# A change to a kernel

A Trainium2 kernel in raw Bass. Each change is traced through the code before it is run; then its result is given, and at the end why.

## The inputs

From the reference program:

~~~python
kernel_name = 'mk_lm_tower_d1_tok_ids2048_r4_e46c6d'
~~~

The reference program's inputs, by name, type and shape:

~~~text
x: int32 [16, 256]
L0_tok_emb_table: float32 [128, 512]
L0_tok_norm_weight: float32 [512]
L0_tok_proj_weight: float32 [512, 512]
L0_attn_Wq: float32 [512, 512]
L0_attn_Wk: float32 [512, 512]
L0_attn_Wv: float32 [512, 512]
L0_attn_Wo: float32 [512, 512]
L0_attn_gamma: float32 [32]
L0_attn_beta: float32 [32]
L0_ffn_SU_ug: float32 [512]
L0_ffn_SU_dp: float32 [2048]
L0_ffn_Wscale_ug: float32 [4096]
L0_ffn_Wscale_dp: float32 [512]
L0_ffn_W_up: float32 [2048, 512]
L0_ffn_W_gate: float32 [2048, 512]
L0_ffn_W_down: float32 [512, 2048]
~~~

## The kernel

This version passes the check below. Parts that the changes do not touch are left out, as marked.

~~~python
from contextlib import ExitStack
import concourse.bass as bass
from concourse import mybir
ALU = mybir.AluOpType
ACT = mybir.ActivationFunctionType
AX = mybir.AxisListType
F32 = mybir.dt.float32
F16 = mybir.dt.float16
I32 = mybir.dt.int32
U32 = mybir.dt.uint32
P = 128
SLOTS = 32
W_TOP = 2.0 ** 12
V_TOP = 2.0 ** 10
A_TOP = 2.0 ** 10
TINY = 1e-30
EXPONENT = 0x7F800000
EARLY = 8
UNITS_IN_SLOT = (1, 1, 2, 1, 1, 1, 2, 1, 1, 1, 2, 1, 1, 1, 2, 1, 1, 1, 1, 1) + (0,) * 12
DOWN_MIX_AT = (18, 19, 20, 21, 22, 23, 24, 25, 26, 27, 28, 29, 30, 31, 34, 35)
SUMS_AT = (4, 8, 12, 15)
O_FLIP_AT = (5, 9, 13, 17)
ROWS_AT = (17, 19, 21, 23)
WO_AT = (18, 20, 22, 24)
X_LOW_AT = (20, 22, 24, 26)
X_FLIP_AT = (21, 23, 25, 27)
X_MIX_AT = (23, 25, 27, 29)
def units_of_slot(s):
    first = EARLY + sum(UNITS_IN_SLOT[:s])
    return list(range(first, first + UNITS_IN_SLOT[s]))
NORM_FROM = 15
BOUND_AT = 24
def down_turns(p):
    return [p] if p < 16 else []
def down_evicts(p):
    return [p - 1] if 1 <= p < 17 else []
def tower(nc, x, emb, norm_w, proj_w, wq, wk, wv, wo, gamma, beta, su_ug, su_dp, wsc_ug, wsc_dp,
          w_up, w_gate, w_down, c_square, c_half, c_column, out):
    VOCAB, D = emb.shape
    BATCH, SEQ = x.shape
    DH = gamma.shape[0]
    H = D // DH
    INTER = w_up.shape[0]
    DC = D // P
    FT = INTER // P
    T = 512
    NB = BATCH * SEQ // T
    QUADS = H // 4
    GROUPS = 2 * INTER // 512
    UNITS = GROUPS * DC
    D_UNITS = FT
    PARAMS = 8 * 16
    assert VOCAB == P and SEQ == 256 and D == 512 and DH == 32 and FT == 16 and T == 2 * SEQ
    x_rows = x.rearrange("(n s) t -> n (s t)", s=2)
    x_cols = x.rearrange("(n s) (c p) -> n p (s c)", s=2, p=P)
    out_rows = out.rearrange("(n s) (c p) d -> n (s c) p d", s=2, p=P)
    def rows(v, n):
        return v.rearrange("(a n) -> a n", a=1).broadcast_to([P, n])
    def in_rows(v):
        return v.rearrange("(c p) -> c p", p=P)
    ctx = ExitStack()
    with ctx:
        def sb(name, shape, dt=F32):
            return ctx.enter_context(nc.sbuf_tensor(name, shape, dt))
        def sem(name):
            return ctx.enter_context(nc.semaphore(name))
        h_table = nc.dram_tensor("h_table", [VOCAB, D], F32, kind="Internal").ap()
        wgu = sb("wgu", [P, GROUPS, 2, DC, 512], F16)
        wd = sb("wd", [P, DC, 2, FT, P], F16)
        att = sb("att", [P, 2, H, P], F16)
        val = sb("val", [P, 2, H, DH + 1], F16)
        wo_t = sb("wo_t", [P, 2, DC, D], F16)
        c16 = sb("c16", [P, 640], F16)
        ident16, cum0, cum1 = c16[:, 0:128], c16[:, 128:384], c16[:, 384:512]
        iota_row = c16[:, 512:640]
        hada16 = sb("hada16", [P, P], F16)
        su_b = sb("su_b", [P, D])
        ccol = sb("ccol", [P, 3])
        eps_col, iota_col = ccol[:, 0:2], ccol[:, 2:3]
        hid = sb("hid", [P, 2, FT, T], F16)
        xT = sb("xT", [P, 2, DC, T], F16)
        h1 = sb("h1", [P, 2, 4, D])
        oT = sb("oT", [P, 2, QUADS, T], F16)
        prod = sb("prod", [P, 2, T])
        x_mid = prod[:, 0, :]
        xn16 = prod[:, 1, :].bitcast(F16)
        p16 = sb("p16", [P, 2, 4, T], F16)
        onehot = p16[:, 1, 3, :].rearrange("p (c v) -> p c v", c=4)
        cnt = sb("cnt", [P, T])
        onehotT = sb("onehotT", [P, T], F16)
        ids_b = sb("ids_b", [P, T], I32)
        ids_c = sb("ids_c", [P, 4], I32)
        ids_f = sb("ids_f", [P, 4])
        wide = sb("wide", [P, D])
        sg = sb("sg", [P, T])
        x16 = sg[:, :].bitcast(F16).rearrange("p (l d) -> p l d", l=2)
        a32 = sb("a32", [P, T])
        h_row = sb("h_row", [P, D])
        o_out = [a32, a32, a32, h_row]
        o16 = h_row[:, :].bitcast(F16).rearrange("p (l d) -> p l d", l=2)
        zr = sb("zr", [P, 4, 4])
        bn = sb("bn", [P, 6])
# ... lines 103 to 113 left out
        def words(v):
            return v.bitcast(F32)
        HID = [words(hid[:, i // 2, 8 * (i % 2):8 * (i % 2) + 8, :].rearrange("p a b -> p (a b)")) for i in range(4)]
        GU = [words(wgu[:, n, :, :, :].rearrange("p a b c -> p (a b c)")) for n in range(GROUPS)]
        WD = [words(wd[:, i, :, :, :].rearrange("p a b c -> p (a b c)")) for i in range(DC)]
        OT, XT = [words(t[:, :, :, :].rearrange("p a b c -> p (a b c)")) for t in (oT, xT)]
# ... lines 120 to 144 left out
        banks = [ctx.enter_context(nc.psum_tensor(f"bank{i}", [P, 512], F32)) for i in range(8)]
        GATE, UP = banks[0:2], banks[2:4]
        Y = banks[0:4]
        PICK = banks[4:6]
        COUNT = banks[7]
        HEADS = [banks[6 + i][:, 0:8 * (DH + 1)].rearrange("p (i d) -> p i d", d=DH + 1) for i in range(2)]
        WOUT = banks[6:8]
        TURN = banks[0:4]
        GATE0, UP0, D_TURN, D_HADA = banks[0], banks[1], banks[2], banks[3]
        SUMS = banks[3]
        TURN_SMALL, VT, PROJ, QKV, SCORE = banks[4:6], banks[6], banks[7], [banks[7], banks[6], banks[5]], banks[4:8]
        names = """c_land e_land p_land w_land0 w_land1 w_land2 w_land3 par_land h_stored
        gu_land0 gu_land1 gu_land2 gu_land3 gu_land4 gu_land5 gu_land6 gu_land7
        ids_land idc_land hrow_land stored
        dve_step pool_step
        emb_ss emb_n t_ready t_copied vt_ready vt_copied proj_ready tok_ready x1_ready qk_ready v_ready
        prm_ready prm_copied hada16_ready
        feat_ready score_ready a_sq a_hi a_lo v_hi v_lo wo_hi wo_lo wo_scale wo_sum
        wv_sq wv_ss wv_diag wo_sq pow_asked pow_given qk_turned qk_copied
        gu_ss gu_rn gu_pow gu_diag turned w_hi w_lo
        n_land0 n_land1 n_land2 n_land3 d_ss d_mix d_diag e_ready e_sum e_pow sc_ready
        d_turned d_copied d_hada d_hi d_lo
        onehotT_ready onehot_ready count_ready count_copied picked p_done ph_done pl_done
        heads_ready den_done rden_done o_done oh_done ol_done o_flipped oT_done
        wo_ready h1_done bn_done mv_done ve_done rstd_done xs_done xa_done xm_done xh_done xl_done
        flip_ready xc_done xhada_ready xThi_done xT_done
        gate_ready up_ready silu_done a_done ah_done al_done y_ready y_done y_last_done""".split()
        S = {n: sem(n) for n in names}
        def column(n):
            return 4 * (n // 2) + FT * (n % 2)
        ctx.enter_context(nc.allow_non_contiguous_dma(reason="short columns"))
        block = ctx.enter_context(nc.Block())
        @block.sync
        def _(sp):
            def quarters(w):
                return w.rearrange("(c p) d -> p c d", p=P)
            nc.sync.dma_start(late[:, 1536:1792], c_square).then_inc(S["c_land"], 16)
            nc.sync.dma_start(emb_s, emb).then_inc(S["e_land"], 16)
            nc.sync.dma_start(nw_b, rows(norm_w, D)).then_inc(S["e_land"], 16)
            nc.sync.dma_start(small_raw[0], quarters(proj_w)).then_inc(S["p_land"], 16)
            for i, w in enumerate((wq, wk, wv, wo)):
                nc.sync.dma_start(small_raw[1 + i], quarters(w)).then_inc(S[f"w_land{i}"], 16)
            nc.sync.dma_start(ids_b[:, :], x_rows[0:1, :].broadcast_to([P, T])).then_inc(S["ids_land"], 16)
            nc.sync.dma_start(ids_c[:, :], x_cols[0, :, :]).then_inc(S["idc_land"], 16)
            def gu_load(n):
                w, g = (w_up if n % 2 else w_gate), n // 2
                nc.sync.dma_start(raw[n].rearrange("p (a b) -> p a b", a=4), quarters(w[512 * g:512 * g + 512, :]))\
                    .then_inc(S[f"gu_land{n}"], 16)
            for n in range(6):
                gu_load(n)
            sp.wait_ge(S["x1_ready"], 1)
            sp.wait_ge(S["h_stored"], 16)
            gu_load(6)
            sp.wait_ge(S["v_ready"], 1)
            sp.wait_ge(S["feat_ready"], 1)
            gu_load(7)
            def norm_load(dt, turned):
                sp.wait_ge(S["turned"], turned)
                nc.sync.dma_start(norm_raw[dt], w_down[dt * P:(dt + 1) * P, :]).then_inc(S[f"n_land{dt}"], 16)
            norm_load(3, 4)
            norm_load(2, 16)
            norm_load(0, 20)
            norm_load(1, 24)
            def load_ids_rows(n):
                sp.wait_ge(S["c_land"], 16)
                sp.wait_ge(S["onehotT_ready"], n)
                nc.sync.dma_start(ids_b[:, :], x_rows[bass.ds(n, 1), :].broadcast_to([P, T])).then_inc(S["ids_land"], 16)
            def load_ids_columns(n):
                sp.wait_ge(S["c_land"], 16)
                sp.wait_ge(S["hrow_land"], 64 * n)
                nc.sync.dma_start(ids_c[:, :], x_cols[bass.ds(n, 1), :, :].rearrange("a p c -> (a p) c"))\
                    .then_inc(S["idc_land"], 16)
            def block_io(b, n):
                for m in range(4):
                    if n is not None and m == 2:
                        load_ids_rows(n)
                    if n is not None and m == 3:
                        load_ids_columns(n)
                    sp.wait_ge(S["c_land"], 16)
                    if m < 3:
                        sp.wait_ge(S["y_done"], 3 * b + m + 1)
                    else:
                        sp.wait_ge(S["y_last_done"], b + 1)
                    nc.sync.dma_start(out_rows[bass.ds(b, 1), m, :, :].rearrange("a p d -> (a p) d"), o_out[m][:, :])\
                        .then_inc(S["stored"], 16)
            load_ids_rows(1)
            load_ids_columns(1)
            with sp.Fori(0, NB - 2) as b:
                block_io(b, b + 2)
            block_io(NB - 2, None)
            block_io(NB - 1, None)
            sp.wait_ge(S["stored"], 16 * 4 * NB)
            sp.wait_ge(S["h_stored"], 16)
        @block.gpsimd
        def _(pool):
            steps = [0]
            def link(ins):
                steps[0] += 1
                ins.then_inc(S["pool_step"], 1)
                pool.wait_ge(S["pool_step"], steps[0])
            link(nc.gpsimd.memset(mhalf[:, :], -0.5))
            def power(dst, src):
                return nc.gpsimd.tensor_tensor(dst, src, mhalf[:, 0:src.shape[1]], ALU.pow)
            def gu_power(n):
                c = slice(column(n), column(n) + 4)
                pool.wait_ge(S["gu_rn"], n + 1)
                power(rn[:, c], ss[:, c]).then_inc(S["gu_pow"], 1)
            pool.wait_ge(S["pow_asked"], 1)
            power(stat[:, 1:2], stat[:, 0:1]).then_inc(S["pow_given"], 1)
            pool.wait_ge(S["pow_asked"], 2)
            power(stat[:, 3:4], stat[:, 2:3]).then_inc(S["pow_given"], 1)
            pool.wait_ge(S["pow_asked"], 3)
            power(stat[:, 5:6], stat[:, 4:5]).then_inc(S["pow_given"], 1)
            pool.wait_ge(S["wv_ss"], 1)
            power(vn[:, 4:8], vn[:, 0:4]).then_inc(S["wv_diag"], 1)
            pool.wait_ge(S["wo_scale"], 2)
            power(red[:, 3:4], red[:, 2:3]).then_inc(S["wo_scale"], 1)
            gu_power(0)
            gu_power(1)
            pool.wait_ge(S["pow_asked"], 4)
            power(stat[:, 96:128], stat[:, 64:96]).then_inc(S["pow_given"], 1)
            gu_power(2)
            def prepare(u):
                n = u // 4 + 3
                if u % 4 == 3 and n < GROUPS:
                    gu_power(n)
            for u in range(EARLY):
                prepare(u)
            def product(n, h):
                if h < H:
                    pool.wait_ge(S["ph_done"], H * n + h + 1)
                    nc.gpsimd.tensor_tensor(p16[:, 1, h % 4, :], prod[:, h % 2, :], p16[:, 0, h % 4, :], ALU.subtract)\
                        .then_inc(S["pl_done"], 1)
            def attend(n, s):
                if s in SUMS_AT:
                    q = SUMS_AT.index(s)
                    pool.wait_ge(S["oh_done"], QUADS * n + q + 1)
                    nc.gpsimd.tensor_tensor(o16[:, 1, :], wide[:, :], o16[:, 0, :], ALU.subtract)\
                        .then_inc(S["ol_done"], 1)
                if s in ROWS_AT:
                    m = ROWS_AT.index(s)
                    pool.wait_ge(S["h_stored"], 16)
                    pool.wait_ge(S["o_flipped"], QUADS * n + QUADS)
                    pool.wait_ge(S["h1_done"], 4 * n + m)
                    nc.gpsimd.indirect_dma_start(h_row[:, :], None, h_table,
                                                 bass.IndirectOffsetOnAxis(ids_c[:, m:m + 1].bitcast(U32), axis=0))\
                        .then_inc(S["hrow_land"], 16)
                if s in WO_AT:
                    m = WO_AT.index(s)
                    pool.wait_ge(S["ve_done"], 4 * n + m + 1)
                    power(rstd[:, m:m + 1], ve[:, m:m + 1]).then_inc(S["rstd_done"], 1)
            def feed(b, s):
                if s < FT:
                    pool.wait_ge(S["ah_done"], FT * b + s + 1)
                    if isinstance(b, int) and b == 0 and s == 8:
                        pool.wait_ge(S["d_turned"], D_UNITS)
                    nc.gpsimd.tensor_tensor(hid[:, 1, s, :], a32[:, :], hid[:, 0, s, :], ALU.subtract)\
                        .then_inc(S["al_done"], 1)
            for s in range(SLOTS):
# ... lines 304 to 307 left out
                if s == BOUND_AT + 1:
                    pool.wait_ge(S["e_ready"], 2)
                    power(red[:, 8:10], red[:, 6:8]).then_inc(S["e_pow"], 1)
            def pair(b, s):
                if s:
                    product(b + 1, s)
                feed(b, s)
                if s == 0:
                    product(b + 1, s)
                attend(b + 1, s)
# ... lines 318 to 327 left out
        def _(dve):
            steps = [0]
            def link(ins):
                steps[0] += 1
                ins.then_inc(S["dve_step"], 1)
                dve.wait_ge(S["dve_step"], steps[0])
            def power_of_two(dst, src):
                return nc.vector.tensor_scalar(dst.bitcast(U32), src.bitcast(U32), EXPONENT, None, ALU.bitwise_and)
            def butterfly(t, v):
                nc.vector.tensor_tensor(t[:, :, 0, :], v[:, :, 0, :], v[:, :, 1, :], ALU.add)
                return nc.vector.tensor_tensor(t[:, :, 1, :], v[:, :, 0, :], v[:, :, 1, :], ALU.subtract)
            def halves(v, b):
                return v.rearrange("p (q a b) -> p q a b", a=2, b=b)
            def gu_norm(n):
                c = slice(column(n), column(n) + 4)
                dve.wait_ge(S["gu_ss"], 4 * n + 4)
                nc.vector.tensor_scalar(ss[:, c], ss[:, c], TINY, None, ALU.max).then_inc(S["gu_rn"], 1)
            def gu_scale(n):
                c = slice(column(n), column(n) + 4)
# ... lines 347 to 357 left out
            def unit(u):
                dve.wait_ge(S["w_hi"], u + 1)
                nc.vector.tensor_tensor(wgu[:, u // 4, 1, u % 4, :], TURN[u % 4][:, :], wgu[:, u // 4, 0, u % 4, :],
                                        ALU.subtract).then_inc(S["w_lo"], 1)
            def prepare(u):
                n = u // 4 + 3
                if u % 4 == 3 and n < GROUPS:
                    gu_norm(n)
                n = u // 4 + 2
                if u % 4 == 2 and n < GROUPS:
                    gu_scale(n)
# ... lines 369 to 384 left out
            def down_unit(v):
                dve.wait_ge(S["d_hi"], v + 1)
                w = wd[:, v // 4, :, 4 * (v % 4):4 * (v % 4) + 4, :].rearrange("p l f d -> p l (f d)")
                nc.vector.scalar_tensor_tensor(w[:, 1, :], D_HADA[:, :], s_w, w[:, 0, :], ALU.mult, ALU.subtract)\
                    .then_inc(S["d_lo"], 1)
            def down_bound(step):
# ... lines 391 to 409 left out
                elif step == 1:
                    dve.wait_ge(S["e_sum"], 1)
                    nc.vector.tensor_scalar(red[:, 6:8], SUMS[:, 0:2], TINY, None, ALU.max).then_inc(S["e_ready"], 1)
                else:
                    dve.wait_ge(S["e_pow"], 1)
# ... lines 415 to 421 left out
            def ids(n):
                dve.wait_ge(S["ids_land"], 16 * (n + 1))
                dve.wait_ge(S["picked"], H * n)
                nc.vector.tensor_scalar(onehotT[:, :], ids_b[:, :], iota_col, None, ALU.is_equal)\
                    .then_inc(S["onehotT_ready"], 1)
                dve.wait_ge(S["idc_land"], 16 * (n + 1))
                dve.wait_ge(S["onehot_ready"], 2 * n)
                nc.vector.tensor_copy(ids_f[:, :], ids_c[:, :]).then_inc(S["onehot_ready"], 1)
                dve.wait_ge(S["onehot_ready"], 2 * n + 1)
                dve.wait_ge(S["heads_ready"], QUADS * n)
                for c in range(4):
                    last = nc.vector.tensor_scalar(onehot[:, c, :], iota_row, ids_f[:, c:c + 1], None, ALU.is_equal)
# ... lines 434 to 447 left out
            dve.wait_ge(S["pow_given"], 2)
            nc.vector.tensor_scalar(h_tok, PROJ[:, :], stat[:, 3:4], None, ALU.mult).then_inc(S["tok_ready"], 1)
            dve.wait_ge(S["tok_ready"], 1)
            link(nc.vector.bn_stats(bn[:, :], h_tok))
            link(nc.vector.bn_aggr(mv[:, :], bn[:, :]))
            nc.vector.tensor_scalar(stat[:, 4:5], mv[:, 1:2], 1e-5, None, ALU.add).then_inc(S["pow_asked"], 1)
            dve.wait_ge(S["pow_given"], 3)
            nc.vector.tensor_scalar(x1, h_tok, mv[:, 0:1], stat[:, 5:6], ALU.subtract, ALU.mult).then_inc(S["x1_ready"], 1)
            dve.wait_ge(S["wv_sq"], 4)
            nc.vector.tensor_scalar(vn[:, 0:4], vn[:, 12:16], TINY, None, ALU.max).then_inc(S["wv_ss"], 1)
            dve.wait_ge(S["wv_diag"], 1)
            link(power_of_two(vn[:, 4:8], vn[:, 4:8]))
# ... lines 460 to 474 left out
            link(nc.vector.reciprocal(gl[:, 4:5], gl[:, 2:3]))
            nc.vector.tensor_scalar(k_o, gl[:, 4:5], 2.0 ** -15 / V_TOP, None, ALU.mult).then_inc(S["wo_scale"], 1)
            def heads(v, n=2 * H):
                return v.rearrange("p (h d) -> p h d", d=DH)
            def wide_row(v, n):
                return v.rearrange("p (a d) -> p a d", a=1).broadcast_to([P, n, DH])
            def per_head(v):
                return v.rearrange("p (h a) -> p h a", a=1).broadcast_to([P, 2 * H, DH])
# ... lines 483 to 504 left out
            def wo_low(k):
                dve.wait_ge(S["wo_hi"], k + 1)
                nc.vector.scalar_tensor_tensor(wo_t[:, 1, k, :], TURN_SMALL[k % 2][:, :], vn[:, k:k + 1], wo_t[:, 0, k, :],
                                               ALU.mult, ALU.subtract).then_inc(S["wo_lo"], 1)
# ... lines 509 to 529 left out
            def product(n, s):
                if s < H:
                    i = H * n + s
                    dve.wait_ge(S["picked"], i + 1)
                    if s == 0:
                        dve.wait_ge(S["count_copied"], n + 1)
                    if not (isinstance(n, int) and i < 2):
                        dve.wait_ge(S["pl_done"], i - 1)
                    nc.vector.tensor_tensor(prod[:, s % 2, :], PICK[s % 2][:, :], cnt[:, :], ALU.mult)\
                        .then_inc(S["p_done"], 1)
            def attend(n, s):
                if s in SUMS_AT:
                    i = QUADS * n + SUMS_AT.index(s)
                    dve.wait_ge(S["heads_ready"], i + 1)
                    for k in range(2):
                        z = HEADS[k][:, :, DH:DH + 1].rearrange("p (m h) a -> p m (h a)", m=2)
                        last = nc.vector.tensor_tensor(zr[:, 2 * k:2 * k + 2, :], z,
                                                       eps_col.rearrange("p (m a) -> p m a", a=1).broadcast_to([P, 2, 4]),
                                                       ALU.add)
                    last.then_inc(S["den_done"], 1)
                    dve.wait_ge(S["den_done"], i + 1)
                    nc.vector.reciprocal(zr[:, :, :], zr[:, :, :]).then_inc(S["rden_done"], 1)
                    dve.wait_ge(S["rden_done"], i + 1)
                    dve.wait_ge(S["ol_done"], i)
                    for k in range(2):
                        last = nc.vector.tensor_tensor(
                            wide[:, 256 * k:256 * k + 256].rearrange("p (i d) -> p i d", d=DH), HEADS[k][:, :, 0:DH],
                            zr[:, 2 * k:2 * k + 2, :].rearrange("p m (h a) -> p (m h) a", a=1).broadcast_to([P, 8, DH]),
                            ALU.mult)
                    last.then_inc(S["o_done"], 1)
                if s in X_LOW_AT:
                    m = X_LOW_AT.index(s)
                    i = 4 * n + m
                    dve.wait_ge(S["xh_done"], i + 1)
                    nc.vector.scalar_tensor_tensor(x16[:, 1, :], wide[:, :], rstd[:, m:m + 1], x16[:, 0, :],
                                                   ALU.mult, ALU.subtract).then_inc(S["xl_done"], 1)
                if s in X_MIX_AT:
                    m = X_MIX_AT.index(s)
                    i = 4 * n + m
                    dve.wait_ge(S["xThi_done"], i + 1)
                    c = slice(m * P, (m + 1) * P)
                    nc.vector.tensor_tensor(xT[:, 1, :, c], PICK[1][:, :].rearrange("p (k t) -> p k t", t=P), xT[:, 0, :, c],
                                            ALU.subtract).then_inc(S["xT_done"], 1)
                if s in WO_AT:
                    m = WO_AT.index(s)
                    i = 4 * n + m
                    dve.wait_ge(S["wo_ready"], i + 1)
                    dve.wait_ge(S["hrow_land"], 16 * (i + 1))
                    row = h1[:, bass.ds(n % 2, 1), m, :].rearrange("p a d -> p (a d)")
# ... lines 579 to 586 left out
                    dve.wait_ge(S["mv_done"], i + 1)
                    nc.vector.tensor_scalar(ve[:, m:m + 1], mv[:, 1:2], 1e-5, None, ALU.add).then_inc(S["ve_done"], 1)
                    dve.wait_ge(S["xl_done"], i)
                    dve.wait_ge(S["ol_done"], QUADS * n + QUADS)
                    nc.vector.scalar_tensor_tensor(wide[:, :], row, mv[:, 0:1], su_b[:, :], ALU.subtract, ALU.mult)\
                        .then_inc(S["xs_done"], 1)
# ... lines 593 to 595 left out
                    butterfly(halves(wide[:, :], 2 * P), halves(x_mid, 2 * P)).then_inc(S["xm_done"], 1)
            def feed(b, s, bank):
                if s < FT:
                    i = FT * b + s
                    dve.wait_ge(S["silu_done"], i + 1)
                    dve.wait_ge(S["up_ready"], i + 1)
                    if s:
                        dve.wait_ge(S["al_done"], i)
                    nc.vector.scalar_tensor_tensor(a32[:, :], bank[:, :], kap[:, s:s + 1], sg[:, :],
                                                   ALU.mult, ALU.mult).then_inc(S["a_done"], 1)
            def finish(b, m):
                i = 4 * b + m
                dve.wait_ge(S["y_ready"], i + 1)
                if m:
                    dve.wait_ge(S["stored"], 16 * i)
                nc.vector.scalar_tensor_tensor(o_out[m][:, :], Y[m][:, :], k_d,
                                               h1[:, bass.ds(b % 2, 1), m, :].rearrange("p a d -> p (a d)"),
                                               ALU.mult, ALU.add).then_inc(S["y_done" if m < 3 else "y_last_done"], 1)
            for s in range(SLOTS):
                product(0, s)
# ... lines 616 to 666 left out
        def _(act):
            squares = {}
            def square_sum(dst, src, name):
                if squares:
                    act.wait_ge(S[squares["last"]], squares[squares["last"]])
                squares[name] = squares.get(name, 0) + 1
                squares["last"] = name
                nc.scalar.activation(sg[:, :], src, ACT.Square, accum_out=dst).then_inc(S[name], 1)
            def copy(dst, src, **kw):
                return nc.scalar.activation(dst, src, ACT.Copy, **kw)
            def gu_squares(n, four=range(4)):
                act.wait_ge(S[f"gu_land{n}"], 16)
                for i in four:
                    square_sum(ss[:, column(n) + i:column(n) + i + 1], raw[n][:, 512 * i:512 * i + 512], "gu_ss")
            def down_squares(dt, i):
                act.wait_ge(S[f"n_land{dt}"], 16)
                square_sum(ssd[:, 4 * dt + i:4 * dt + i + 1], norm_raw[dt][:, 512 * i:512 * i + 512], "d_ss")
            def unit(u):
                act.wait_ge(S["turned"], u + 1)
                if u == 28:
                    act.wait_ge(S["a_lo"], 4)
                copy(wgu[:, u // 4, 0, u % 4, :], TURN[u % 4][:, :]).then_inc(S["w_hi"], 1)
            for dst, src in ((c16[:, :], c_half), (ccol[:, :], c_column), (gb[:, 0:DH], rows(gamma, DH)),
                             (gb[:, DH:2 * DH], rows(beta, DH)), (prm[0:16, :], in_rows(su_dp)),
# ... lines 691 to 695 left out
            def small_copy(u):
                act.wait_ge(S["t_ready"], u + 1)
                copy(small_t[u // 4][:, u % 4, :], TURN_SMALL[u % 2][:, :]).then_inc(S["t_copied"], 1)
            for u in range(4):
                small_copy(u)
                if u == 1:
                    act.wait_ge(S["vt_ready"], 1)
                    copy(xTf, VT[:, :]).then_inc(S["vt_copied"], 1)
            act.wait_ge(S["proj_ready"], 1)
            square_sum(stat[:, 11:12], PROJ[:, :], "emb_ss")
# ... lines 706 to 712 left out
            act.wait_ge(S["vt_ready"], 2)
            copy(xTf, VT[:, :]).then_inc(S["vt_copied"], 1)
            for u in range(12, 16):
                small_copy(u)
# ... lines 717 to 721 left out
            act.wait_ge(S["v_ready"], 1)
            copy(val[:, 0, :, 0:DH], QKV[2][:, :].rearrange("p (h d) -> p h d", d=DH), scale=V_TOP).then_inc(S["v_hi"], 1)
            unit(0)
            unit(1)
            def wo_high(k):
                if k == 0:
                    act.wait_ge(S["wo_scale"], 4)
                act.wait_ge(S["t_ready"], 17 + k)
                copy(wo_t[:, 0, k, :], TURN_SMALL[k % 2][:, :], scale=vn[:, k:k + 1]).then_inc(S["wo_hi"], 1)
            wo_high(0)
            wo_high(1)
# ... lines 733 to 739 left out
            for i in range(2):
                act.wait_ge(S["qk_turned"], i + 1)
                copy(qkT[:, 512 * i:512 * i + 512], banks[6 + i][:, :]).then_inc(S["qk_copied"], 1)
            gu_squares(3)
            act.wait_ge(S["score_ready"], 1)
# ... lines 745 to 747 left out
            for j in range(4):
                act.wait_ge(S["a_sq"], j + 1)
                copy(att_v[:, 0, j, :, :], sq[:, j, :].rearrange("p (q v) -> p q v", v=P), scale=32.0).then_inc(S["a_hi"], 1)
            unit(6)
            unit(7)
            gu_squares(4)
            def product(n, s):
                if s == 0:
                    act.wait_ge(S["count_ready"], n + 1)
                    act.wait_ge(S["p_done"], H * n)
                    copy(cnt[:, :], COUNT[:, :]).then_inc(S["count_copied"], 1)
                if s < H:
                    i = H * n + s
                    act.wait_ge(S["p_done"], i + 1)
                    if s % 4 == 0:
                        act.wait_ge(S["heads_ready"], QUADS * n + s // 4)
                    copy(p16[:, 0, s % 4, :], prod[:, s % 2, :]).then_inc(S["ph_done"], 1)
            def attend(n, s):
                if s in SUMS_AT:
                    q = SUMS_AT.index(s)
                    act.wait_ge(S["o_done"], QUADS * n + q + 1)
                    copy(o16[:, 0, :], wide[:, :]).then_inc(S["oh_done"], 1)
                if s in O_FLIP_AT:
                    q = O_FLIP_AT.index(s)
                    act.wait_ge(S["o_flipped"], QUADS * n + q + 1)
                    if q == 0:
                        act.wait_ge(S["wo_ready"], 4 * n)
                    copy(oT[:, :, q, :], banks[6][:, :].bitcast(F16).rearrange("p (l t) -> p l t", l=2))\
                        .then_inc(S["oT_done"], 1)
                if s in X_FLIP_AT:
                    m = X_FLIP_AT.index(s)
                    act.wait_ge(S["flip_ready"], 4 * n + m + 1)
                    act.wait_ge(S["xhada_ready"], 4 * n + m)
                    copy(xn16, PICK[0][:, :].bitcast(F16)).then_inc(S["xc_done"], 1)
                if s in X_MIX_AT:
                    m = X_MIX_AT.index(s)
                    act.wait_ge(S["xhada_ready"], 4 * n + m + 1)
                    if m == 0:
                        act.wait_ge(S["up_ready"], FT * n)
                    copy(xT[:, 0, :, m * P:(m + 1) * P], PICK[1][:, :].rearrange("p (k t) -> p k t", t=P))\
                        .then_inc(S["xThi_done"], 1)
            def x_high(n, s):
                if s - 1 in WO_AT:
                    m = WO_AT.index(s - 1)
                    act.wait_ge(S["xm_done"], 4 * n + m + 1)
                    act.wait_ge(S["rstd_done"], 4 * n + m + 1)
                    act.wait_ge(S["flip_ready"], 4 * n + m)
                    copy(x16[:, 0, :], wide[:, :], scale=rstd[:, m:m + 1]).then_inc(S["xh_done"], 1)
            def down_copy(v):
                act.wait_ge(S["d_turned"], v + 1)
                if v >= 2:
                    act.wait_ge(S["d_hada"], v - 1)
                copy(wt[:, v % 2, :], D_TURN[:, :]).then_inc(S["d_copied"], 1)
            def down_unit(v):
                act.wait_ge(S["d_hada"], v + 1)
                if v == 0:
                    act.wait_ge(S["e_ready"], 3)
                if v == 8:
                    act.wait_ge(S["d_mix"], 16)
                copy(wd[:, v // 4, 0, 4 * (v % 4):4 * (v % 4) + 4, :].rearrange("p f d -> p (f d)"), D_HADA[:, :], scale=s_w)\
                    .then_inc(S["d_hi"], 1)
            def feed(b, s, bank, between=()):
                if s < FT:
                    i = FT * b + s
                    act.wait_ge(S["gate_ready"], i + 1)
                    nc.scalar.activation(sg[:, :], bank[:, :], ACT.Silu, scale=sc[:, s:s + 1]).then_inc(S["silu_done"], 1)
            def feed_high(b, s):
                if s < FT:
                    act.wait_ge(S["a_done"], FT * b + s + 1)
                    if isinstance(b, int) and b == 0 and s == 8:
                        act.wait_ge(S["d_turned"], D_UNITS)
                    copy(hid[:, 0, s, :], a32[:, :]).then_inc(S["ah_done"], 1)
            for s in range(SLOTS):
                us = units_of_slot(s)
# ... lines 822 to 870 left out
        def _(pe):
            mm = nc.tensor.matmul
            def turn(bank, pieces, rights, done):
                for i in range(4):
                    if rights is None:
                        last = nc.tensor.transpose(bank[:, i * P:(i + 1) * P], pieces(i), ident)
                    else:
                        last = mm(bank[:, i * P:(i + 1) * P], pieces(i), rights(i), start=True, stop=True)
                last.then_inc(done, 1)
            def split_mm(dst, w, v, first, final):
                mm(dst, w[0], v[0], start=first, stop=False)
                mm(dst, w[0], v[1], start=False, stop=False)
                return mm(dst, w[1], v[0], start=False, stop=final)
            def turn_unit(u):
                n, k = u // 4, u % 4
                if u >= 4:
                    pe.wait_ge(S["w_lo"], u - 3)
                if k == 0:
                    pe.wait_ge(S["gu_diag"], n + 1)
                turn(TURN[u % 4], lambda i: raw[n][:, 512 * i + k * P:512 * i + (k + 1) * P],
                     lambda i: gu_diags[n % 2][:, i, :], S["turned"])
            def down_turn(v):
                dt, fq = v // 4, v % 4
                if v == 0:
                    pe.wait_ge(S["d_diag"], 1)
                    pe.wait_ge(S["w_lo"], UNITS)
                else:
                    pe.wait_ge(S["d_copied"], v)
                pe.wait_ge(S["d_mix"], 4 * dt + 4)
                turn(D_TURN, lambda i: down_path[dt][-1][:, (4 * fq + i) * P:(4 * fq + i + 1) * P],
                     lambda i: d_diag[:, dt, :], S["d_turned"])
            def down_hada(v):
                pe.wait_ge(S["d_copied"], v + 1)
                if v:
                    pe.wait_ge(S["d_lo"], v)
                else:
                    pe.wait_ge(S["e_ready"], 2)
                mm(D_HADA[:, :], hada, wt[:, v % 2, :], start=True, stop=True).then_inc(S["d_hada"], 1)
            pe.wait_ge(S["c_land"], 16)
            def small_unit(u):
                if u >= 2 and u < 18:
                    pe.wait_ge(S["t_copied"], u - 1)
                if u >= 18:
                    pe.wait_ge(S["wo_lo"], u - 17)
                w = small_raw[u // 4]
                k = u % 4
                r = (lambda i: v_diag[:, i, :]) if u // 4 == 3 else None
                turn(TURN_SMALL[u % 2], lambda i: w[:, i, k * P:(k + 1) * P], r, S["t_ready"])
# ... lines 919 to 924 left out
            pe.wait_ge(S["par_land"], PARAMS)
            nc.tensor.transpose(SUMS[:, 64:116], prm, ident[0:52, 0:52]).then_inc(S["prm_ready"], 1)
            pe.wait_ge(S["vt_copied"], 1)
            pe.wait_ge(S["t_copied"], 4)
# ... lines 929 to 979 left out
            def attend(n, s):
                if s == 0:
# ... lines 982 to 989 left out
                    last.then_inc(S["count_ready"], 1)
                for h in (0, 1) if s == 0 else (s + 1,) if s + 1 < H else ():
                    i = H * n + h
                    if h == 0:
                        pe.wait_ge(S["onehotT_ready"], n + 1)
                        pe.wait_ge(S["a_lo"], 4)
                    if h < 2:
                        pe.wait_ge(S["xT_done"], 4 * n)
                    if not (isinstance(n, int) and i < 2):
                        pe.wait_ge(S["p_done"], i - 1)
                    mm(PICK[h % 2][:, :], att[:, 0, h, :], onehotT[:, :], start=True, stop=False)
                    mm(PICK[h % 2][:, :], att[:, 1, h, :], onehotT[:, :], start=False, stop=True).then_inc(S["picked"], 1)
                if s in SUMS_AT:
                    q = SUMS_AT.index(s)
                    pe.wait_ge(S["pl_done"], H * n + 4 * q + 4)
                    pe.wait_ge(S["oT_done"], QUADS * n + q)
                    if q == 0:
                        pe.wait_ge(S["count_copied"], n + 1)
                    for m in range(4):
                        for j in range(4):
                            for w, p in ((0, 0), (1, 0), (0, 1)):
                                first = m % 2 == 0 and j == 0 and w == 0 and p == 0
                                final = m % 2 == 1 and j == 3 and p == 1
                                last = mm(HEADS[m // 2][:, 4 * (m % 2) + j, :], p16[:, p, j, m * P:(m + 1) * P],
                                          val[:, w, 4 * q + j, :], start=first, stop=final, skip_group_check=True)
                    last.then_inc(S["heads_ready"], 1)
                if s in O_FLIP_AT:
                    q = O_FLIP_AT.index(s)
                    pe.wait_ge(S["ol_done"], QUADS * n + q + 1)
                    bank = banks[6][:, :].bitcast(F16)
                    for l in range(2):
                        for m in range(4):
                            c = (4 * l + m) * P
                            last = nc.tensor.transpose(bank[:, c:c + P], o16[:, l, m * P:(m + 1) * P], ident16)
                    last.then_inc(S["o_flipped"], 1)
                if s in X_FLIP_AT:
                    m = X_FLIP_AT.index(s)
                    pe.wait_ge(S["xl_done"], 4 * n + m + 1)
                    pe.wait_ge(S["xc_done"], 4 * n + m)
                    bank = PICK[0][:, :].bitcast(F16)
                    for i in range(2):
                        for k in range(DC):
                            c = (DC * i + k) * P
                            last = nc.tensor.transpose(bank[:, c:c + P], x16[:, i, k * P:(k + 1) * P], ident16)
                    last.then_inc(S["flip_ready"], 1)
                if s in X_MIX_AT:
                    m = X_MIX_AT.index(s)
                    pe.wait_ge(S["xc_done"], 4 * n + m + 1)
                    pe.wait_ge(S["xT_done"], 4 * n + m)
                    if isinstance(n, int) and n == 0 and m == 0:
                        pe.wait_ge(S["hada16_ready"], 1)
                    mm(PICK[1][:, :], hada16[:, :], xn16[:, 0:512], start=True, stop=False)
                    mm(PICK[1][:, :], hada16[:, :], xn16[:, 512:1024], start=False, stop=True).then_inc(S["xhada_ready"], 1)
                if s in WO_AT:
                    m = WO_AT.index(s)
                    if m == 0:
                        pe.wait_ge(S["oT_done"], QUADS * n + QUADS)
                        pe.wait_ge(S["wo_lo"], 4)
                    if m >= 2:
                        pe.wait_ge(S["h1_done"], 4 * n + m - 1)
                    c = slice(m * P, m * P + P)
                    for k in range(DC):
                        last = split_mm(WOUT[m % 2][:, :], [oT[:, i, k, c] for i in range(2)],
                                        [wo_t[:, i, k, :] for i in range(2)], k == 0, k == DC - 1)
                    last.then_inc(S["wo_ready"], 1)
            def feed_half(s, half, bank, done):
                n = 2 * (s // 4) + half
                c = slice(P * (s % 4), P * (s % 4) + P)
                for k in range(DC):
                    last = split_mm(bank[:, :], [wgu[:, n, l, k, c] for l in range(2)],
                                    [xT[:, l, k, :] for l in range(2)], k == 0, k == DC - 1)
                last.then_inc(done, 1)
            def feed_down(b, s):
                m, part = (s - FT) // 4, (s - FT) % 4
                if m == 0:
                    pe.wait_ge(S["al_done"], FT * b + 4 * part + 4)
                    if part == 0:
                        pe.wait_ge(S["silu_done"], FT * b + FT - 1)
                        pe.wait_ge(S["a_done"], FT * b + FT - 1)
                if m == 1 and part == 0:
                    pe.wait_ge(S["a_done"], FT * b + FT)
                c = slice(m * P, m * P + P)
# ... lines 1072 to 1076 left out
            def feed(b, s):
                if s < FT:
                    i = FT * b + s
                    if s == 0:
                        pe.wait_ge(S["xT_done"], 4 * b + 4)
                    if s == 1 and isinstance(b, int):
                        pe.wait_ge(S["y_last_done"], b)
# ... lines 1084 to 1102 left out
            for s in range(SLOTS):
                if s < FT:
                    if s == 0:
                        pe.wait_ge(S["xT_done"], 4)
                        pe.wait_ge(S["w_lo"], UNITS)
                    else:
# ... lines 1109 to 1134 left out
_INS = ["x", "L0_tok_emb_table", "L0_tok_norm_weight", "L0_tok_proj_weight", "L0_attn_Wq", "L0_attn_Wk", "L0_attn_Wv",
        "L0_attn_Wo", "L0_attn_gamma", "L0_attn_beta", "L0_ffn_SU_ug", "L0_ffn_SU_dp", "L0_ffn_Wscale_ug",
        "L0_ffn_Wscale_dp", "L0_ffn_W_up", "L0_ffn_W_gate", "L0_ffn_W_down"]
def constants(seq):
# ... lines 1139 to 1146 left out
    half = np.concatenate([ident, causal[:P], causal[P:, P:], np.tile(np.arange(P), (P, 1))], axis=1)
# ... lines 1148 to 1150 left out
def kernel(**inputs):
# ... lines 1152 to 1159 left out
    for name, a in given.items():
        arrays[f"in_{name}"] = a
        args.append(nc.dram_tensor(f"in_{name}", a.shape, mybir.dt.from_np(a.dtype), kind="ExternalInput").ap())
    shape = (batch, seq, given["L0_tok_emb_table"].shape[1])
    out = nc.dram_tensor("out", shape, F32, kind="ExternalOutput").ap()
# ... lines 1165 to 1167 left out
~~~

## The check

Each version is built for the chip and then run in the instruction-level simulator with its race detector on. The run must end, and the outputs must be finite and agree with the reference within bounds. A version can fail by a data race, a semaphore race, a deadlock, NaN or inf, wrong values, a read of memory that it has not written, or a refusal by the build. The simulator fills memory that was never written with NaN and refuses most reads of bytes that still belong to an earlier tile. The race detector takes semaphore waits and drains, with what follows from them, as order. Queue order serves between TensorE's matmuls and transposes, except in the row-tile case below; on another engine it does not order a compute instruction's write after an earlier compute instruction's read, whatever the distance. It also counts as data races, when nothing orders them, two engines on one PSUM bank and 32-partition quadrant, reads included; two matmuls from different row tiles of one tiling mode into one bank and quadrant; and two Pool instructions in which different Q7 cores both read or both write the same 16 partitions, the cores being counted from each operand's start partition. A wait on an engine's compute instruction covers its earlier compute instructions. Most reads of SBUF or PSUM bytes last written under another tensor's name are refused, padding included.

## Change 1, to the kernel above

~~~diff
--- before.py
+++ after.py
@@ -19,11 +19,9 @@
 UNITS_IN_SLOT = (1, 1, 2, 1, 1, 1, 2, 1, 1, 1, 2, 1, 1, 1, 2, 1, 1, 1, 1, 1) + (0,) * 12
 DOWN_MIX_AT = (18, 19, 20, 21, 22, 23, 24, 25, 26, 27, 28, 29, 30, 31, 34, 35)
 SUMS_AT = (4, 8, 12, 15)
-O_FLIP_AT = (5, 9, 13, 17)
 ROWS_AT = (17, 19, 21, 23)
 WO_AT = (18, 20, 22, 24)
 X_LOW_AT = (20, 22, 24, 26)
-X_FLIP_AT = (21, 23, 25, 27)
 X_MIX_AT = (23, 25, 27, 29)
 def units_of_slot(s):
     first = EARLY + sum(UNITS_IN_SLOT[:s])
@@ -80,7 +78,7 @@
         hid = sb("hid", [P, 2, FT, T], F16)
         xT = sb("xT", [P, 2, DC, T], F16)
         h1 = sb("h1", [P, 2, 4, D])
-        oT = sb("oT", [P, 2, QUADS, T], F16)
+        oT = sb("oT", [P, QUADS, 2, T], F16)
         prod = sb("prod", [P, 2, T])
         x_mid = prod[:, 0, :]
         xn16 = prod[:, 1, :].bitcast(F16)
@@ -165,9 +163,9 @@
         n_land0 n_land1 n_land2 n_land3 d_ss d_mix d_diag e_ready e_sum e_pow sc_ready
         d_turned d_copied d_hada d_hi d_lo
         onehotT_ready onehot_ready count_ready count_copied picked p_done ph_done pl_done
-        heads_ready den_done rden_done o_done oh_done ol_done o_flipped oT_done
+        heads_ready den_done rden_done o_done oh_done ol_done oT_done
         wo_ready h1_done bn_done mv_done ve_done rstd_done xs_done xa_done xm_done xh_done xl_done
-        flip_ready xc_done xhada_ready xThi_done xT_done
+        xc_done xhada_ready xThi_done xT_done
         gate_ready up_ready silu_done a_done ah_done al_done y_ready y_done y_last_done""".split()
         S = {n: sem(n) for n in names}
         def column(n):
@@ -214,7 +212,24 @@
                 sp.wait_ge(S["hrow_land"], 64 * n)
                 nc.sync.dma_start(ids_c[:, :], x_cols[bass.ds(n, 1), :, :].rearrange("a p c -> (a p) c"))\
                     .then_inc(S["idc_land"], 16)
-            def block_io(b, n):
+            def o_turn(n, q):
+                sp.wait_ge(S["ol_done"], QUADS * n + q + 1)
+                if q == 0:
+                    sp.wait_ge(S["wo_ready"], 4 * n)
+                nc.sync.dma_start_transpose(oT[:, q, :, :].rearrange("p l (m t) -> p (l m) t", t=P),
+                                            o16.rearrange("p l d -> p (l d)")).then_inc(S["oT_done"], 16)
+            def x_turn(n, m):
+                sp.wait_ge(S["xl_done"], 4 * n + m + 1)
+                if not (isinstance(n, int) and n == 0 and m == 0):
+                    sp.wait_ge(S["xhada_ready"], 4 * n + m)
+                nc.sync.dma_start_transpose(xn16.rearrange("p (k t) -> p k t", t=P),
+                                            x16.rearrange("p l d -> p (l d)")).then_inc(S["xc_done"], 16)
+            def block_io(b, n, turning):
+                for q in range(QUADS):
+                    if turning is not None:
+                        o_turn(turning, q)
+                if turning is not None:
+                    x_turn(turning, 0)
                 for m in range(4):
                     if n is not None and m == 2:
                         load_ids_rows(n)
@@ -227,12 +242,18 @@
                         sp.wait_ge(S["y_last_done"], b + 1)
                     nc.sync.dma_start(out_rows[bass.ds(b, 1), m, :, :].rearrange("a p d -> (a p) d"), o_out[m][:, :])\
                         .then_inc(S["stored"], 16)
+                    if turning is not None and m < 3:
+                        x_turn(turning, m + 1)
             load_ids_rows(1)
+            for q in range(QUADS):
+                o_turn(0, q)
+            for m in range(4):
+                x_turn(0, m)
             load_ids_columns(1)
             with sp.Fori(0, NB - 2) as b:
-                block_io(b, b + 2)
-            block_io(NB - 2, None)
-            block_io(NB - 1, None)
+                block_io(b, b + 2, b + 1)
+            block_io(NB - 2, None, NB - 1)
+            block_io(NB - 1, None, None)
             sp.wait_ge(S["stored"], 16 * 4 * NB)
             sp.wait_ge(S["h_stored"], 16)
         @block.gpsimd
@@ -284,7 +305,7 @@
                 if s in ROWS_AT:
                     m = ROWS_AT.index(s)
                     pool.wait_ge(S["h_stored"], 16)
-                    pool.wait_ge(S["o_flipped"], QUADS * n + QUADS)
+                    pool.wait_ge(S["oT_done"], 16 * (QUADS * n + QUADS))
                     pool.wait_ge(S["h1_done"], 4 * n + m)
                     nc.gpsimd.indirect_dma_start(h_row[:, :], None, h_table,
                                                  bass.IndirectOffsetOnAxis(ids_c[:, m:m + 1].bitcast(U32), axis=0))\
@@ -766,19 +787,9 @@
                 if s in SUMS_AT:
                     q = SUMS_AT.index(s)
                     act.wait_ge(S["o_done"], QUADS * n + q + 1)
+                    if not (isinstance(n, int) and n == 0 and q == 0):
+                        act.wait_ge(S["oT_done"], 16 * (QUADS * n + q))
                     copy(o16[:, 0, :], wide[:, :]).then_inc(S["oh_done"], 1)
-                if s in O_FLIP_AT:
-                    q = O_FLIP_AT.index(s)
-                    act.wait_ge(S["o_flipped"], QUADS * n + q + 1)
-                    if q == 0:
-                        act.wait_ge(S["wo_ready"], 4 * n)
-                    copy(oT[:, :, q, :], banks[6][:, :].bitcast(F16).rearrange("p (l t) -> p l t", l=2))\
-                        .then_inc(S["oT_done"], 1)
-                if s in X_FLIP_AT:
-                    m = X_FLIP_AT.index(s)
-                    act.wait_ge(S["flip_ready"], 4 * n + m + 1)
-                    act.wait_ge(S["xhada_ready"], 4 * n + m)
-                    copy(xn16, PICK[0][:, :].bitcast(F16)).then_inc(S["xc_done"], 1)
                 if s in X_MIX_AT:
                     m = X_MIX_AT.index(s)
                     act.wait_ge(S["xhada_ready"], 4 * n + m + 1)
@@ -791,7 +802,8 @@
                     m = WO_AT.index(s - 1)
                     act.wait_ge(S["xm_done"], 4 * n + m + 1)
                     act.wait_ge(S["rstd_done"], 4 * n + m + 1)
-                    act.wait_ge(S["flip_ready"], 4 * n + m)
+                    if not (isinstance(n, int) and n == 0 and m == 0):
+                        act.wait_ge(S["xc_done"], 16 * (4 * n + m))
                     copy(x16[:, 0, :], wide[:, :], scale=rstd[:, m:m + 1]).then_inc(S["xh_done"], 1)
             def down_copy(v):
                 act.wait_ge(S["d_turned"], v + 1)
@@ -1002,7 +1014,8 @@
                 if s in SUMS_AT:
                     q = SUMS_AT.index(s)
                     pe.wait_ge(S["pl_done"], H * n + 4 * q + 4)
-                    pe.wait_ge(S["oT_done"], QUADS * n + q)
+                    if not (isinstance(n, int) and n == 0 and q == 0):
+                        pe.wait_ge(S["o_done"], QUADS * n + q)
                     if q == 0:
                         pe.wait_ge(S["count_copied"], n + 1)
                     for m in range(4):
@@ -1013,28 +1026,9 @@
                                 last = mm(HEADS[m // 2][:, 4 * (m % 2) + j, :], p16[:, p, j, m * P:(m + 1) * P],
                                           val[:, w, 4 * q + j, :], start=first, stop=final, skip_group_check=True)
                     last.then_inc(S["heads_ready"], 1)
-                if s in O_FLIP_AT:
-                    q = O_FLIP_AT.index(s)
-                    pe.wait_ge(S["ol_done"], QUADS * n + q + 1)
-                    bank = banks[6][:, :].bitcast(F16)
-                    for l in range(2):
-                        for m in range(4):
-                            c = (4 * l + m) * P
-                            last = nc.tensor.transpose(bank[:, c:c + P], o16[:, l, m * P:(m + 1) * P], ident16)
-                    last.then_inc(S["o_flipped"], 1)
-                if s in X_FLIP_AT:
-                    m = X_FLIP_AT.index(s)
-                    pe.wait_ge(S["xl_done"], 4 * n + m + 1)
-                    pe.wait_ge(S["xc_done"], 4 * n + m)
-                    bank = PICK[0][:, :].bitcast(F16)
-                    for i in range(2):
-                        for k in range(DC):
-                            c = (DC * i + k) * P
-                            last = nc.tensor.transpose(bank[:, c:c + P], x16[:, i, k * P:(k + 1) * P], ident16)
-                    last.then_inc(S["flip_ready"], 1)
                 if s in X_MIX_AT:
                     m = X_MIX_AT.index(s)
-                    pe.wait_ge(S["xc_done"], 4 * n + m + 1)
+                    pe.wait_ge(S["xc_done"], 16 * (4 * n + m + 1))
                     pe.wait_ge(S["xT_done"], 4 * n + m)
                     if isinstance(n, int) and n == 0 and m == 0:
                         pe.wait_ge(S["hada16_ready"], 1)
@@ -1043,13 +1037,13 @@
                 if s in WO_AT:
                     m = WO_AT.index(s)
                     if m == 0:
-                        pe.wait_ge(S["oT_done"], QUADS * n + QUADS)
+                        pe.wait_ge(S["oT_done"], 16 * (QUADS * n + QUADS))
                         pe.wait_ge(S["wo_lo"], 4)
                     if m >= 2:
                         pe.wait_ge(S["h1_done"], 4 * n + m - 1)
                     c = slice(m * P, m * P + P)
                     for k in range(DC):
-                        last = split_mm(WOUT[m % 2][:, :], [oT[:, i, k, c] for i in range(2)],
+                        last = split_mm(WOUT[m % 2][:, :], [oT[:, k, i, c] for i in range(2)],
                                         [wo_t[:, i, k, :] for i in range(2)], k == 0, k == DC - 1)
                     last.then_inc(S["wo_ready"], 1)
             def feed_half(s, half, bank, done):
~~~

### Trace

1. The hunks, in order.
 - `O_FLIP_AT` and `X_FLIP_AT` go.
 - `oT` becomes `[P, QUADS, 2, T]`, with the same bytes.
 - Semaphores `o_flipped` and `flip_ready` go.
 - The sync queue gains `o_turn` (o16 in h_row to oT, `oT_done` +16) and `x_turn` (x16 in sg to xn16 in prod[:,1], `xc_done` +16). They are placed after `load_ids_rows(1)` and inside `block_io`.
 - Pool's row gather waits on `oT_done` at 16 × count.
 - ACT loses two PSUM copies; its o16 copy now waits on `oT_done`, and its x16 copy on `xc_done`.
 - PE loses the o and x transposes. Its HEADS matmuls wait on `o_done`, and its mix and wo waits are scaled by 16. The wo operand is `oT[:, k, i, c]`.

2. Shapes of the new transfers. `o16` is `[128, 2, 512]` F16, flattened to `[128, 1024]`. The target `oT[:, q, :, :]` has l stepping 512 and m stepping 128, so `(l m)` merges to 8 blocks of 128. The old code put block `(4 * l + m)` at that same place in bank 6. The Trainium skill's DMA page asks for a 2-byte dtype, SBUF target, a partition count that is a multiple of 16, and an SP or ACT queue. All four hold for fp16 on sync. `oT[:, k, i, c]` in `split_mm` matches the new axis order.

3. Two transposing streams at once? Every transpose is on the sync queue, so there is one stream. `o_turn(n, q+1)` needs `ol_done` of q+1, which needs `oh_done`, and that copy waits for `oT_done` at 16·(4n+q+1). For x the same chain runs through `xh_done` and `xc_done`. Only one transfer per semaphore is in flight, so each multiple of 16 is a true completion.

4. Does removing the bank 6 flip leave HEADS unprotected? HEADS uses banks 6 and 7. The q=1 matmuls now wait for `o_done` ≥ 1, which DVE raises after its last HEADS read; the earlier `den_done` read precedes it on the DVE. WOUT reuses banks 6 and 7 only after `oT_done` 64, which follows the fourth `o_done`. PICK[0] merely loses two users. That closes for the banks.

5. Are the SBUF reuses ordered? h_row is overwritten by the gather only after `oT_done` reaches 64 (n=0). x16 low is written by DVE after `xh_done`, whose ACT copy waits for `xc_done`. xn16 is overwritten only after `xhada_ready` 4n+m. For n=0, m=0 the skipped wait would have been for 0. The pool reads of prod[:,1] precede `ol_done` and thus `xl_done`, because HEADS waits on `pl_done` for each quad.

6. Where does the first `o_turn` stand on the sync queue? That queue executes waits in program order. Before it come:
 after the earlier loads and their waits, `norm_load(3, 4)`, `norm_load(2, 16)`, `norm_load(0, 20)`, `norm_load(1, 24)`, then `load_ids_rows(1)`, then `o_turn(0, 0)`.
 `norm_load(1, 24)` has `sp.wait_ge(S["turned"], turned)`, so `o_turn(0, 0)` is not issued until PE has finished 24 weight units (0 to 23). Does anything needed for those 24 units wait for `oT_done`?

7. The consumers of the first transpose. ACT `attend(0, s)` at s=4 (q=0) has no `oT_done` wait, so the copy runs and Pool raises `ol_done` to 1. At s=8 (q=1) ACT first waits `o_done` ≥ 2. DVE supplies that: it needs `heads_ready` 2 and `ol_done` ≥ 1, both available. Next comes
 `act.wait_ge(S["oT_done"], 16 * (QUADS * n + q))`, that is ≥ 16. Only `o_turn(0, 0)` supplies this.

8. The units ACT has copied when it reaches s=8. `units_of_slot` starts at `EARLY` = 8. Slots 0 to 7 hold 1+1+2+1+1+1+2+1 = 10 units, which are 8 to 17. Slot 8 holds unit 18, slot 9 unit 19, slot 10 units 20 and 21, slot 11 unit 22, slot 12 unit 23. The order of calls within an ACT slot is left out. In the later case, with the slot's units before attend, ACT has done units 0 to 18 and `w_hi` = 19. In the other case it is 18.

9. How far can PE run ahead of ACT? `turn_unit(u)` contains `pe.wait_ge(S["w_lo"], u - 3)`, because TURN has four banks. DVE's `unit(u)` waits `w_hi` ≥ u+1, so `w_lo` is at most 19 while ACT is held. Unit 22 needs 19 and may run, which makes `turned` 23. Unit 23 needs `w_lo` ≥ 20, so `w_hi` ≥ 20, which is ACT's unit 19 in slot 9. It cannot come while ACT waits in slot 8. Hence `turned` stops at 23 at most, one short of 24.

10. Closing the ring, with values:
 - sync: `norm_load(1, 24)` waits `turned` 24, seen ≤ 23;
 - PE: unit 23 waits `w_lo` 20, seen ≤ 19;
 - DVE: unit 19 waits `w_hi` 20;
 - ACT: slot 8 waits `oT_done` 16, seen 0;
 - `oT_done` waits for sync to leave `norm_load`.
 Before the change ACT's slot 8 depended only on PE's flip at slot 5, with no sync queue in the chain. The ring could open only if ACT's unseen slot loop copied unit 19 ahead of `attend(0, 8)`. The printed `us = units_of_slot(s)` inside `for s in range(SLOTS)` speaks against that.

11. Could `load_ids_rows(1)` also block? It needs `c_land` 16 and `onehotT_ready` 1, raised by DVE's `ids(0)`, so it passes. `load_ids_columns(1)` waits `hrow_land` 64 after the x turns. The rows need `h1_done` 3, and `x_turn(0, 3)` needs the same work, so no extra ring arises there.

12. A look at the steady loop. `block_io(b, b+2, b+1)` issues four o turns and x turn 0, then stores with x turns between them. `y_done` for m=0 comes near slot 19 and `x_turn(., 1)` near 22; m=1 near 23, turn 2 near 24; m=2 near 27, turn 3 before the mix at 29. The order of the sync waits follows the slots. The exact interleaving of the finishes is left out, so this is not a finding.

13. Weighing. The operands look legal and the new reads and overwrites are ordered. The fault met first is the prologue ring of step 10: ACT's second o16 copy needs a transpose queued behind a load that needs unit 23. It lies on every schedule, given the slot order. A refusal of the transposing transfer by the builder is a lesser possibility. The forecast is a deadlock.

Verdict before the run: it deadlocks (chance of passing: 14 in 100).

### Result

The version deadlocked.

~~~text
DeadlockException: Deadlock detected!
simulate(): machine quiescent with 35 timeline(s) still parked — deadlock:
  core 0 I-2252: parked on SemWait { wait: SyncWait { sync_type: semaphore, id: 193, ant_name: Some("oT_done"), wait_mode: sem_ge_imm, wait_value: Some(16), wait_reg: None }, receive_overhead_ns: 8 }
  core 0 I-296: parked on SemWait { wait: SyncWait { sync_type: semaphore, id: 191, ant_name: Some("oh_done"), wait_mode: sem_ge_imm, wait_value: Some(2), wait_reg: None }, receive_overhead_ns: 35 }
  core 0 I-3348: parked on SemWait { wait: SyncWait { sync_type: semaphore, id: 162, ant_name: Some("w_lo"), wait_mode: sem_ge_imm, wait_value: Some(20), wait_reg: None }, receive_overhead_ns: 29 }
[cut]
~~~

## Trying a fix

Step 10 found this fault. The message confirms its ring: I-2252 is ACT's wait for `oT_done` 16, and I-3348 is PE's wait for `w_lo` 20 before unit 23. I-296, parked on `oh_done` 2, follows from the held o16 copy. The printed list is cut. `o_turn(0, 0)` must precede `norm_load(1, 24)`.

~~~diff
--- before.py
+++ after.py
@@ -203,5 +203,4 @@
             norm_load(2, 16)
             norm_load(0, 20)
-            norm_load(1, 24)
             def load_ids_rows(n):
                 sp.wait_ge(S["c_land"], 16)
@@ -245,6 +244,8 @@
                     if turning is not None and m < 3:
                         x_turn(turning, m + 1)
+            o_turn(0, 0)
+            norm_load(1, 24)
             load_ids_rows(1)
-            for q in range(QUADS):
+            for q in range(1, QUADS):
                 o_turn(0, q)
             for m in range(4):
~~~

Unit 19 needs only `w_lo` 16, so `norm_load(0, 20)` passes while ACT is held, and `ol_done` 1 releases `o_turn(0, 0)`. ACT then copies unit 19, `turned` reaches 24, and the later turns follow. No count changes. The remaining risks lie in parts the deadlock hid: the transpose's element order, the early aliases of `oT`, and store waits standing before x turns in `block_io`, where the places of `finish` are left out. Chance of passing: 66 in 100.

The patched version passed the check.

The pass confirms that the ring is gone. It does not prove a chip run, since the patched version was not run on one. The patch cures the fault and keeps every transpose on sync. In return, `norm_load(1, 24)` now also waits for `ol_done` 1. "must precede" is too strong for the whole kernel: it holds while both stand on the sync queue and the slots of the units and the other waits stay as they are, and the skill also allows ACT's queue for a DMA transpose.

## Why change 1 failed

One queue executes its waits in program order, so a transfer placed behind a wait inherits everything that wait needs. The rule comes from the code's own order of waits. Before the change no o-turn went through sync: PE's flip and ACT's PSUM copy did that work, so the wait for 24 units could not hold it back. A chip would hang too: the Trainium skill's page on debugging hangs lists unsatisfiable semaphore waits as a cause.

The trace in hindsight. Steps 6 to 10 decided it: the sync order, the slot-8 wait, and the count of units. One statement is false, in step 10: "ACT's slot 8 depended only on PE's flip at slot 5". The old slot-8 copy waited for `o_done` 2, so it also needed DVE, the HEADS matmuls and Pool's `pl_done`. The words "with no sync queue in the chain" are too wide as well: those matmuls rest on `onehotT`, made from the `ids_b` that sync loads early. The norm loads were outside that chain. The conclusion stands, because the o-turn itself did not pass through sync. Step 8 rested on ACT's left-out slot loop, but gave both orders, 18 or 19. The message settles it at 19: PE had passed `w_lo` 19 for unit 22 and was parked on 20. Step 12 left the interleaving in the steady loop open, and the patched version passed with it unchanged. Step 13's doubt about a build refusal was answered by the deadlocking run, which had already been built; the pass of the patched version also bears out the values.

To carry over. When work moves to another queue, list the waits already ahead of it in that queue, and check by count that none needs progress which the moved work's own consumer must first release.
